# A change to a kernel

A Trainium2 kernel in raw Bass. Each change is traced through the code before it is run; then its result is given, and at the end why.

## The inputs

From the reference program:

~~~python
kernel_name = 'mk_vit_tower_d1_tok_img768_r4_cad461'
~~~

The reference program's inputs, by name, type and shape:

~~~text
x: float32 [64, 3, 96, 96]
L0_tok_ln1_g: float32 [768]
L0_tok_ln1_b: float32 [768]
L0_tok_W_lin: float32 [768, 192]
L0_tok_b_lin: float32 [192]
L0_tok_ln2_g: float32 [192]
L0_tok_ln2_b: float32 [192]
L0_tok_pos_embedding: float32 [1, 37, 192]
L0_tok_cls_token: float32 [1, 1, 192]
L0_attn_Wq: float32 [192, 512]
L0_attn_Wk: float32 [192, 512]
L0_attn_Wv: float32 [192, 768]
L0_attn_Wrk: float32 [32, 512]
L0_attn_r_w_bias: float32 [8, 64]
L0_attn_r_r_bias: float32 [8, 64]
L0_attn_Wo: float32 [768, 192]
L0_attn_bo: float32 [192]
L0_ffn_Wg: float32 [192, 8]
L0_ffn_W1: float32 [8, 192, 768]
L0_ffn_b1: float32 [8, 768]
L0_ffn_W2: float32 [8, 768, 192]
L0_ffn_b2: float32 [8, 192]
~~~

## The kernel

This version passes the check below. Parts that the changes do not touch are left out, as marked.

~~~python
from contextlib import ExitStack
import numpy as np
import concourse.bass as bass
from concourse import mybir
F32 = mybir.dt.float32
BF16 = mybir.dt.bfloat16
FP16 = mybir.dt.float16
F32R = mybir.dt.float32r
I32 = mybir.dt.int32
ALU = mybir.AluOpType
ACT = mybir.ActivationFunctionType
AX = mybir.AxisListType
B, C, IMG, PATCH = 64, 3, 96, 16
NH = IMG // PATCH
D = 192
T = NH * NH + 1
H, K, V, F = 8, 64, 96, 32
R = 2 * T - 1
E, HID = 8, 4 * D
CAP = int(1.25 * B * T * 2 / E)
EPS = 1e-5
IPG = 3
G = IPG * T
NG = -(-B // IPG)
STEPS = NG // 2
ROWS = NG * G
LAST = B * T - (NG - 1) * G
G2 = 2 * G
KD = D // 2
HB = H // 2
# ... lines 31 to 33 left out
SPLIT = 96
PD = C * PATCH * PATCH
PC = PD // 128
XF = NH * PD
TAIL = 4
XW = D + TAIL
NT = -(-CAP // 128)
HALF = CAP // 2
# ... lines 42 to 48 stand in the diff
LEAST = -0.25 - 2.0 ** -24
HALF_ULP = 2.0 ** -25
# ... lines 51 to 69 left out
def build(nc, x, ln1_g, ln1_b, W_lin, b_lin, ln2_g, ln2_b, pos_embedding, cls_token,
          Wq, Wk, Wv, Wrk, r_w_bias, r_r_bias, Wo, bo, Wg, W1, b1, W2, b2,
          c_ident, c_block, c_ind, c_pos, c_iota, c_upper, c_real, c_tok, c_blank, out):
    h_dram = nc.dram_tensor("h_tokens", [ROWS, D], F32).ap()
# ... lines 74 to 76 left out
    with ExitStack() as ctx:
        def sb(name, shape, dt=F32):
            return ctx.enter_context(nc.sbuf_tensor(name, shape, dt))
        phase = ctx.enter_context(ExitStack())
        def early(name, shape, dt=F32):
            return phase.enter_context(nc.sbuf_tensor(name, shape, dt))
        def sem(name):
            return ctx.enter_context(nc.semaphore(name))
        PS = ctx.enter_context(nc.psum_tensor("PS", [128, 8, 512], F32))
        ident = sb("ident", [128, 128])
        eidx = sb("eidx", [128, E])
        h_all = sb("h_all", [G, NG + 2, D])
# ... lines 89 to 95 left out
        wh = early("wh", [128, 3, NQKV], F32R)
        wl = early("wl", [128, 2, NQKV], F32R)
        wide = early("wide", [128, (NH // 2) * XF])
        block = early("block", [G, G])
        ind = early("ind", [G, IPG])
        pos_f = early("pos_f", [F, R])
        iota8 = early("iota8", [G, 2, E])
        upper = early("upper", [G, G])
        real = early("real", [G, NG])
        tok = early("tok", [G, NG])
        ones = early("ones", [128, 128])
        zeros = early("zeros", [128, D])
# ... lines 108 to 111 left out
        cB = early("cB", [128, D])
        g2B = early("g2B", [128, D])
        b2B = early("b2B", [128, D])
        xT = early("xT", [128, 3, G2], F32R)
        wrk = early("wrk", [F, H * K])
        rk = early("rk", [128, HB, R])
        rwb = early("rwb", [128, HB])
        rrb = early("rrb", [128, HB])
        wo = early("wo", [128, HC, D])
        boB = early("boB", [G, D])
        wg = early("wg", [KD, 2, E])
        def carve(memory):
            at = [0]
            def piece(parts, n, dt=F32):
                words = n if dt is F32 else n // 2
                a, at[0] = at[0], at[0] + words
                assert at[0] <= memory.shape[1]
                v = memory[0:parts, a:a + words]
                return v if dt is F32 else v.bitcast(dt)
            return piece
        xv = wide[:, :].rearrange("p (j w f) -> p j w f", j=NH // 2, w=NH)
        piece = carve(wide)
        wraw = piece(128, 3 * NQKV).rearrange("p (b n) -> p b n", b=3)
        piece = carve(wide)
        qw = piece(128, HB * G2).rearrange("p (m n) -> p m n", m=HB)
        qr = piece(128, HB * G2).rearrange("p (m n) -> p m n", m=HB)
        kT = piece(128, HB * G2).rearrange("p (m n) -> p m n", m=HB)
        v_sb = piece(G, 2 * H * V).rearrange("p (g n) -> p g n", g=2)
        rel = piece(G, 2 * H * R).rearrange("p (g n) -> p g n", g=2)
        relw = piece(G, 2 * H * T).rearrange("p (g n) -> p g n", g=2)
        sc = piece(G, 2 * H * T).rearrange("p (g n) -> p g n", g=2)
        pb = piece(G, 2 * H * G).rearrange("p (g n) -> p g n", g=2)
        pT = piece(G, 2 * H * G).rearrange("p (g n) -> p g n", g=2)
        o_sb = piece(G, 2 * H * V).rearrange("p (g n) -> p g n", g=2)
        piece = carve(wide)
        mpb = piece(G, NG * E * WAYS).rearrange("p (g e k) -> p g e k", g=NG, e=E)
        piece(1, 1384)
        mp = piece(G, NG * E).rearrange("p (a b) -> p a b", a=NG)
        piece(1, 2816)
        ab = piece(G, NG * 2 * E, BF16).rearrange("p (a b c) -> p a b c", a=NG, b=2)
        na = piece(G, E)
        posx = piece(G, NG * E).rearrange("p (a b) -> p a b", a=NG)
        posy = piece(G, NG * E).rearrange("p (a b) -> p a b", a=NG)
        pos = piece(G, NG * E).rearrange("p (a b) -> p a b", a=NG)
# ... lines 156 to 167 left out
        rs1 = early("rs1", [128, NH // 2, NH])
# ... lines 169 to 220 left out
        phase.enter_context(narrow_stage)
        narrow = narrow_stage.enter_context(nc.sbuf_tensor("narrow", [128, 60 * D], F32))
# ... lines 223 to 229 stand in the diff
        clsP = piece(64, D)
        piece = carve(narrow)
# ... lines 232 to 259 left out
        s_const = sem("const_loaded")
        s_early = sem("tok_weights_loaded")
        s_x = [[sem(f"x_loaded{j}_{f}") for f in range(2)] for j in range(NH // 2)]
        s_aw = sem("attn_weights_loaded")
# ... lines 264 to 267 left out
        s_rkp = sem("rk_psum")
        s_wc = sem("w_centred")
        s_rk = sem("rk_ready")
        s_xrc = [sem(f"routed_rows_copied{g}") for g in range(2)]
        s_cls = sem("cls_ready")
        s_tT = sem("tok_transposed")
        s_tTa = sem("tok_evac_act")
        s_tz = sem("tok_product")
        s_tze = sem("tok_product_used")
        s_v1 = sem("tok_var1")
        s_r1 = sem("tok_rstd1")
        s_v2 = sem("tok_var2")
        s_r2 = sem("tok_rstd2")
        s_tn = sem("tok_normed")
        s_pos = sem("positions_ready")
        s_hb = sem("h_with_bias")
        s_wsel = sem("routing_weights_ready")
        s_ht = sem("tok_rows_ready")
# ... lines 286 to 292 stand in the diff
        s_xn = sem("ln1_rows")
        s_xTp = sem("xT_psum")
        s_xTh = sem("xT_high")
        s_xT = sem("xT_ready")
        s_qkv = sem("qkv_weights_loaded")
        s_wh = sem("qkv_weights_high")
        s_wl = sem("qkv_weights_low")
        s_qp = sem("q_psum")
# ... lines 301 to 327 left out
        s_xr = [sem(f"ln2_rows{g}") for g in range(2)]
# ... lines 329 to 375 left out
        def bc(ap, shape):
            return ap.to_broadcast(shape)
        def heads(bank, n):
            return PS[0:G, bank:bank + 2, :].rearrange("p a (h t) -> p (a h) t", h=HB)[:, :, 0:n]
# ... lines 380 to 382 left out
            return PS[:, bank:bank + 2, :].rearrange("p a n -> p (a n)")[:, 0:CAP]
# ... lines 384 to 394 stand in the diff
            row = lambda ap: ap.rearrange("(a d) -> a d", a=1)
            sp.dma_start(blin[:, :], row(b_lin)).then_inc(s_early, 16)
# ... lines 397 to 459 stand in the diff
                for g in range(2):
                    base = (2 * s + g) * (IPG * REL_IMG)
                    sp.wait_ge(s_re[g], s + 1)
                    for i in range(IPG):
                        for t0, t1 in ((0, 32), (32, T)):
                            sp.dma_start(rows_of(base + i * REL_IMG + t0 * WIDE, t1 - t0, WIDE),
                                         rel[i * T + t0:i * T + t1, g, :]).then_inc(s_ro[g], 16)
# ... lines 467 to 488 left out
            def load_biases(e, p):
                sp.dma_start(b1s[:, p], b1[bass.ds(e, 1)].rearrange("a p c -> p (a c)")).then_inc(s_eb[p], 16)
                sp.dma_start(b2e[:, p], bc(b2[bass.ds(e, 1)], [128, D])).then_inc(s_eb[p], 16)
# ... lines 492 to 494 left out
            for p0, p1 in ((0, SPLIT), (SPLIT, G)):
                sp.dma_start(og[p0:p1], h_all[p0:p1, 0:NG - 1]).then_inc(s_h2, 16)
            for p0, p1 in ((0, LAST // 16 * 16), (LAST // 16 * 16, LAST)):
                sp.dma_start(sums[(NG - 1) * G + p0:(NG - 1) * G + p1], h_all[p0:p1, NG - 1]).then_inc(s_h2, 16)
# ... lines 499 to 502 left out
            for p0, p1 in ((0, SPLIT), (SPLIT, G)):
                sp.dma_start(xs[p0:p1], xr_all[p0:p1]).then_inc(s_xs, 16)
# ... lines 505 to 528 left out
            sp.dma_start(out.rearrange("(p n) d -> p (n d)", p=64),
                         sums[0:B * T].rearrange("(p n) d -> p (n d)", p=64)).then_inc(s_out, 16)
# ... lines 531 to 533 left out
        def _(pe):
            pe.wait_ge(s_early, 16 * N_EARLY)
# ... lines 536 to 540 left out
            units = [(j, w) for j in range(NH // 2) for w in range(NH)]
# ... lines 542 to 548 stand in the diff
                    last = pe.transpose(PS[:, 2 * (u % 2) + c // 3, 128 * (c % 3):128 * (c % 3) + 128],
                                        xv[:, j, w, 128 * c:128 * c + 128], ident[:, :])
                last.then_inc(s_tT, 1)
            def tok_product(u):
# ... lines 553 to 555 left out
                if u >= 4:
                    pe.wait_ge(s_tze, u - 3)
# ... lines 558 to 560 left out
                last.then_inc(s_tz, 1)
            tok_transpose(0)
            for c in range(PC):
                pe.matmul(PS[:, 7, 0:D], bc(bb1[:, c:c + 1], [128, 128]), W_raw[:, c, :], start=(c == 0), stop=False)
            pe.matmul(PS[:, 7, 0:D], ones[0:1, :], blin[:, :], start=False, stop=True).then_inc(s_brow, 1)
            pe.wait_ge(s_wc, 1)
            for u in range(len(units)):
# ... lines 568 to 580 stand in the diff
                    pe.wait_ge(s_v[1], s)
                for g in range(2):
                    for k in range(2):
                        last = pe.transpose(PS[:, 2, k * G2 + g * G:k * G2 + (g + 1) * G],
                                            xn[:, g, k * 64:k * 64 + 128], ident[0:G, 0:G])
                last.then_inc(s_xTp, 1)
            def project(m2, w0, bank, done):
                for m in (2 * m2, 2 * m2 + 1):
                    for nth, (w, b_) in enumerate(BLOCKS):
                        lhsT = (wh, wl)[w][:, b_, w0 + m * 128:w0 + (m + 1) * 128]
                        last = pe.matmul(PS[:, bank, (m % 2) * G2:(m % 2 + 1) * G2], lhsT, xT[:, b_, :],
                                         start=(nth == 0 and m % 2 == 0), stop=(nth == len(BLOCKS) - 1),
                                         skip_group_check=True)
# ... lines 594 to 658 left out
            def step(s):
                before_ = not is_step(s, 0)
# ... lines 661 to 684 left out
                else:
                    pe.wait_ge(s_rk, 1)
# ... lines 687 to 693 left out
                if before_:
# ... lines 695 to 698 left out
                    pe.wait_ge(s_o[0], s)
# ... lines 700 to 705 stand in the diff
                    outputs_transposed(1)
                if not before_:
                    pe.wait_ge(s_k, 2)
                values(1)
                if before_:
# ... lines 711 to 726 left out
            def last_step():
# ... lines 728 to 762 left out
                for c in range(HC):
                    at = slice(c * G, c * G + T)
# ... lines 765 to 768 left out
                keep_warm(5, 2)
# ... lines 770 to 777 stand in the diff
            step(1)
            with pe.Fori(2, STEPS) as s:
                step(s)
# ... lines 781 to 794 left out
            for n in range(LEVELS):
                pe.wait_ge(s_enough, n + 1)
                pe.matmul(PS[:, 3, 0:1], sums_to[:, n, :], enough[:, n:n + 1], start=(n == 0), stop=True,
                          skip_group_check=True).then_inc(s_dig, 1)
                keep_warm(5 if n < LEVELS - 1 else 0, 1)
            pe.wait_ge(s_thr, LEVELS)
            pe.transpose(PS[0:G, 3, 128:256], bc(last_in[:, :], [128, G]), ident[:, :]).then_inc(s_dig, 1)
# ... lines 802 to 805 left out
            for g in range(NG):
                one = ab[:, g:g + 1, :, :].rearrange("p a c e -> p a (c e)")
                last = pe.matmul(PS[0:G, 7, (g + 1) * width:(NG + 1) * width].rearrange("p (a c) -> p a c", c=width),
                                 onesb[:, :], bc(one, [G, NG - g, width]), start=False, stop=True,
                                 skip_group_check=True)
# ... lines 811 to 859 left out
            def results(e):
# ... lines 861 to 864 left out
                for i in range(NT):
# ... lines 866 to 871 left out
                    for c in range(HC):
# ... lines 873 to 875 left out
                        pe.matmul(PS[0:n, bank, 0:D], hTl[:, c, at], w2hl[:, c, 0, :], start=(c == 0), stop=False,
                                  skip_group_check=True)
# ... lines 878 to 894 left out
        def _(act):
            for u in range(UNITS):
                act.wait_ge(s_tT, u + 1)
                if u >= 2:
# ... lines 899 to 904 stand in the diff
            def queries(s, q, bias, done):
                for m in range(HB):
                    if m % 2 == 0:
                        act.wait_ge(s_qp, s * 2 + m // 2 + 1)
                    last = nc.scalar.activation(q[:, m, :], PS[:, 1 - m // 2, (m % 2) * G2:(m % 2 + 1) * G2],
                                                ACT.Identity, bias=bias[:, m:m + 1], scale=K ** -0.5)
                last.then_inc(done, 1)
            def relative(s, g):
# ... lines 913 to 915 left out
                nc.scalar.copy(rel[:, g, :].rearrange("p (a n) -> p a n", a=2),
                               PS[0:G, (6, 0)[g]:(8, 2)[g], 0:HB * R]).then_inc(s_re[g], 1)
# ... lines 918 to 921 left out
            def values(s, g):
                act.wait_ge(s_vp[g], s + 1)
                nc.scalar.copy(v_sb[:, g, :].rearrange("p (a n) -> p a n", a=2),
                               PS[0:G, 2 * g:2 * g + 2, 0:HB * V]).then_inc(s_v[g], 1)
# ... lines 926 to 931 left out
            def gate_rows(s):
                act.wait_ge(s_xrp, s + 1)
                nc.scalar.copy(xnT[:, :, :].rearrange("p k n -> p (k n)"), PS[0:KD, 3, 0:2 * G2]).then_inc(s_xrT, 1)
# ... lines 935 to 938 left out
            def gap_exp(b_, at):
                act.wait_ge(s_d, b_ + 1)
                nc.scalar.activation(ex[:, at], ex[:, at], ACT.Exp).then_inc(s_e, 1)
            def last_step():
# ... lines 943 to 946 left out
                nc.scalar.activation(pb[0:T, 1, :].rearrange("p (h i t) -> p h i t", h=H, i=IPG)[:, :, 0, :],
                                     sc[0:T, 1, :].rearrange("p (h t) -> p h t", h=H), ACT.Exp).then_inc(s_p[1], 1)
                outputs(s, 0)
                act.wait_ge(s_otp[1], s + 1)
                nc.scalar.copy(oTh[:, 1, :].rearrange("p (a c n) -> p a c n", a=2, c=3)[:, :, :, 0:T],
                               PS[:, 4:6, 0:3 * G].rearrange("p a (c n) -> p a c n", c=3)[:, :, :, 0:T]
                               ).then_inc(s_oth[1], 1)
                gap_exp(0, slice(0, EARLY))
# ... lines 955 to 957 left out
                for a, z in REPEATS_ACT:
# ... lines 959 to 969 stand in the diff
                    probs(s - 1, 0)
                if before_ and not is_step(s, 1):
                    logits(s - 2)
                queries(s, qr, rrb, s_qr)
                queries(s, qw, rwb, s_q)
                if before_:
                    probs(s - 1, 1)
                relative(s, 0)
                relative(s, 1)
                for g in range(2):
                    if before_:
                        outputs(s - 1, g)
                    values(s, g)
                rows_transposed(s + 1)
                if before_:
                    gate_rows(s - 1)
# ... lines 986 to 996 left out
            for n in range(LEVELS):
# ... lines 998 to 1003 left out
                if n == 0:
                    act.wait_ge(s_mp, 4)
                    nc.scalar.copy(ohe[:, :, :, :], oh[:, :, :, :].rearrange("p k g e -> p e k g")).then_inc(s_ohe, 1)
# ... lines 1007 to 1020 left out
            def expert(e, p, i2, first):
# ... lines 1022 to 1024 left out
                for c in range(HC):
                    act.wait_ge(s_hp, e * HC + c + 1)
                    src = PS[:, hidden_bank(c):hidden_bank(c) + 2, 0:HALF]
# ... lines 1028 to 1055 left out
        def _(dve):
            v = nc.vector
            def ch(ins):
                dve.drain()
            v.memset(ones[:, :], 1.0)
            v.memset(zeros[:, :], 0.0).then_inc(s_set, 1)
            v.memset(meanw[:, :], 1.0 / PD).then_inc(s_set, 1)
# ... lines 1063 to 1075 left out
            for n in range(LEVELS):
                v.tensor_scalar(sums_to[:, n, :], same_group[:, :], level_step(n), None, ALU.mult)
                v.tensor_scalar(try_at[:, n:n + 1], part_of[:, 1:2], level_step(n), level_step(n) + LEAST - HALF_ULP,
                                ALU.mult, ALU.add)
            dve.drain()
            v.tensor_copy(thr[:, 0:1], try_at[:, 0:1]).then_inc(s_ktab, 1)
            dve.wait_ge(s_early, 16 * N_EARLY)
            for c in range(PC):
                last = v.tensor_scalar(W_cen[:, c, :], W_raw[:, c, :], g1[:, c:c + 1], None, ALU.mult)
            last.then_inc(s_gw, 1)
# ... lines 1086 to 1092 stand in the diff
                dve.drain()
                for w in range(NH):
                    last = v.bn_aggr(mv1[:, j, w, :], bn1[:, j, w, :, :])
                ch(last)
                v.tensor_scalar(ve1[:, j, :], mv1[:, j, :, 1], EPS, None, ALU.add).then_inc(s_v1, 1)
            dve.wait_ge(s_mean, 1)
            for c in range(PC):
                last = v.tensor_tensor(W_cen[:, c, :], W_cen[:, c, :], PS[:, 6, 0:D], ALU.subtract)
# ... lines 1101 to 1105 left out
            v.tensor_copy(cB[:, :], PS[:, 7, 0:D]).then_inc(s_cb, 1)
            dve.wait_ge(s_cb, 1)
            def ln2_stats(j, f):
                ws = range(f * NF, (f + 1) * NF)
                dve.wait_ge(s_tze, j * NH + (f + 1) * NF)
                for w in ws:
                    last = v.bn_stats(bnt[:, j, w, :], zt[:, j, w, :])
                ch(last)
                for w in ws:
                    last = v.bn_aggr(mvt[:, j, w, :], bnt[:, j, w, :])
                ch(last)
                v.tensor_scalar(vet[:, j, f * NF:(f + 1) * NF], mvt[:, j, f * NF:(f + 1) * NF, 1], EPS, None, ALU.add
                                ).then_inc(s_v2, 1)
            def ln2_rows(j, f):
                dve.wait_ge(s_r2, 2 * j + f + 1)
                for w in range(f * NF, (f + 1) * NF):
# ... lines 1122 to 1157 stand in the diff
                    ch(v.bn_aggr(mv[:, g, :], st[:, :]))
                v.tensor_scalar(ve[:, :], mv[:, :, 1], EPS, None, ALU.add).then_inc(s_va, 1)
            def ln1_rows(s):
                dve.wait_ge(s_ra, s + 1)
                for g in range(2):
                    last = v.tensor_scalar(xn[:, g, :], h_all[:, 2 * s + g, :], mv[:, g, 0:1], rs[:, g:g + 1],
                                           ALU.subtract, ALU.mult)
                last.then_inc(s_xn, 1)
            def rows_low(s):
                dve.wait_ge(s_xTh, s + 1)
                ch(v.tensor_tensor(xT[:, 2, :], PS[:, 2, G2:2 * G2], xT[:, 1, :].bitcast(F32), ALU.subtract))
                v.tensor_tensor(xT[0:64, 1, :], PS[0:64, 2, 0:G2], xT[0:64, 0, :].bitcast(F32),
                                ALU.subtract).then_inc(s_xT, 1)
            def keys(s):
                for m2 in range(2):
                    dve.wait_ge(s_kp, s * 2 + m2 + 1)
                    v.tensor_copy(kT[:, 2 * m2:2 * m2 + 2, :].rearrange("p m n -> p (m n)"),
                                  PS[:, 2 + m2, 0:2 * G2]).then_inc(s_k, 1)
            def softmax(s):
                for g in range(2):
# ... lines 1178 to 1181 left out
                    images = 1 if g and is_step(s, STEPS - 1) else IPG
# ... lines 1183 to 1190 left out
                    v.tensor_tensor(a3, a3, bc(mx[:, g, :].rearrange("p (h a) -> p h a", a=1), [G, H, T]),
                                    ALU.subtract).then_inc(s_sh[g], 1)
            def masked(s):
                for g in range(2):
                    dve.wait_ge(s_ptp[g], s + 1)
                    v.tensor_tensor(pT[:, g, :].rearrange("p (h t) -> p h t", h=H), heads(4 - 2 * g, G),
                                    bc(block[:, :].rearrange("p (a t) -> p a t", a=1), [G, H, G]),
                                    ALU.mult).then_inc(s_pt[g], 1)
# ... lines 1199 to 1231 left out
            def step(s):
                before_ = not is_step(s, 0)
                if before_:
                    softmax(s - 1)
                keys(s)
                if before_:
                    masked(s - 1)
                    outputs_low(s - 1, 0)
                ln1_var(s + 1)
                if before_:
                    outputs_low(s - 1, 1)
                ln1_rows(s + 1)
                if before_:
                    residual(s - 1)
                rows_low(s + 1)
# ... lines 1247 to 1276 left out
            def repeat_prios(a, z):
                v.tensor_copy(mpb[:, a:z], bc(mp[:, a:z, :].rearrange("p g (e a) -> p g e a", a=1),
                                              [G, z - a, E, WAYS])).then_inc(s_mp, 1)
            def last_step():
# ... lines 1281 to 1286 left out
                v.tensor_tensor(pT[:, 0, :].rearrange("p (h t) -> p h t", h=H), heads(4, G),
                                bc(block[:, :].rearrange("p (a t) -> p a t", a=1), [G, H, G]),
                                ALU.mult).then_inc(s_pt[0], 1)
# ... lines 1290 to 1299 left out
                for g, r in ((0, G), (1, T)):
                    dve.wait_ge(s_op[g], s + 1)
                    v.tensor_tensor(o_sb[0:r, g, :].rearrange("p (h t) -> p h t", h=H), heads(4 - 2 * g, V)[0:r],
                                    bc(rinv[0:r, g, :].rearrange("p (h a) -> p h a", a=1), [r, H, V]),
                                    ALU.mult).then_inc(s_o[g], 1)
# ... lines 1305 to 1307 left out
                v.tensor_tensor(part(oTl), PS[:, 4:6, 0:3 * G].rearrange("p a (c n) -> p a c n", c=3)[:, :, :, 0:T],
                                part(oTh).bitcast(F32), ALU.subtract).then_inc(s_ot[1], 1)
# ... lines 1310 to 1318 left out
                choice_weights(1, after)
# ... lines 1320 to 1340 stand in the diff
            last_step()
# ... lines 1342 to 1436 left out
            def results(e, p, i, more):
# ... lines 1438 to 1440 left out
                for n in range(NT):
# ... lines 1442 to 1453 left out
                    for m in (n - 1, n) if n in (1, 3) else (n,):
                        r = tile_rows(m)
                        v.scalar_tensor_tensor(ye[0:r, p, m, :], PS[0:r, 4 + m % 4, 0:D], wsel[0:r, p, m:m + 1],
                                               ye[0:r, p, m, :], ALU.mult, ALU.add).then_inc(s_ye, 1)
# ... lines 1458 to 1475 left out
        def _(pool):
            p_ = nc.gpsimd
# ... lines 1478 to 1482 left out
            p_.iota(slot_no[:, :, :], [[0, E], [128, NT]], base=B * T + 1, channel_multiplier=1,
                    allow_small_or_imprecise_dtypes=True).then_inc(s_iota, 1)
            pool.wait_ge(s_setv, 1)
            def rstd1(j):
                pool.wait_ge(s_v1, j + 1)
                rsqrt(rs1[:, j, :], ve1[:, j, :]).then_inc(s_r1, 1)
            def rstd2(j, f):
                pool.wait_ge(s_v2, 2 * j + f + 1)
# ... lines 1491 to 1527 stand in the diff
            def bias(s):
                pool.wait_ge(s_xn, s + 1)
                hs = h_all[:, bass.ds(2 * s, 2), :]
                p_.tensor_tensor(hs, hs, bc(boB[:, :].rearrange("p (a d) -> p a d", a=1), [G, 2, D]),
                                 ALU.add).then_inc(s_hb, 1)
            def ln2(s):
                for g in range(2):
                    pool.wait_ge(s_vb[g], s + 1)
                    rsqrt(rs2[:, g:g + 1], ve2[:, g:g + 1]).then_inc(s_rb[g], 1)
# ... lines 1537 to 1543 stand in the diff
            with pool.Fori(1, STEPS) as s:
# ... lines 1545 to 1553 left out
            p_.tensor_copy(xr_all[:, :, D + 2], i1[:, :]).then_inc(s_tail, 1)
            p_.memset(xe[:, :, :, :], 0.0).then_inc(s_xe0, 1)
# ... lines 1556 to 1568 left out
            def scatter(e):
# ... lines 1570 to 1573 left out
                if e == E - 1:
                    for n in range(NT):
                        r = tile_rows(n)
                        p_.indirect_dma_start(acc[0:r, n, :], None, sums,
                                              bass.IndirectOffsetOnAxis(ap=gid[0:r, e, n:n + 1], axis=0),
                                              bounds_check=B * T - 1, oob_is_err=False).then_inc(s_one[n], 16)
# ... lines 1580 to 1607 left out
def constants():
    f = np.float32
    r = np.arange(G)
    block = (r[:, None] // T == r[None, :] // T).astype(f)
    ind = (r[:, None] // T == np.arange(IPG)[None, :]).astype(f)
    positions = np.arange(-T + 1, T).astype(f)
# ... lines 1614 to 1646 left out
        args.append(nc.dram_tensor(name, a.shape, mybir.dt.from_np(a.dtype), kind="ExternalInput").ap())
# ... lines 1648 to 1651 left out
~~~

## The check

Each version is built for the chip and then run in the instruction-level simulator with its race detector on. The run must end, and the outputs must be finite and agree with the reference within bounds. A version can fail by a data race, a semaphore race, a deadlock, NaN or inf, wrong values, a read of memory that it has not written, or a refusal by the build. The simulator fills memory that was never written with NaN and refuses most reads of bytes that still belong to an earlier tile. The race detector takes semaphore waits and drains, with what follows from them, as order. Queue order serves between TensorE's matmuls and transposes, except in the row-tile case below; on another engine it does not order a compute instruction's write after an earlier compute instruction's read, whatever the distance. It also counts as data races, when nothing orders them, two engines on one PSUM bank and 32-partition quadrant, reads included; two matmuls from different row tiles of one tiling mode into one bank and quadrant; and two Pool instructions in which different Q7 cores both read or both write the same 16 partitions, the cores being counted from each operand's start partition. A wait on an engine's compute instruction covers its earlier compute instructions. Most reads of SBUF or PSUM bytes last written under another tensor's name are refused, padding included.

## Change 1, to the kernel above

~~~diff
--- before.py
+++ after.py
@@ -42,7 +42,11 @@
 HC = HID // 128
 NQKV = 2 * H * K + H * V
 HIGH_BY_DVE = (1, 3)
-N_EARLY, N_CONST, N_QKV, N_AW = 5, 17, 12, 7
+N_EARLY, N_CONST, N_QKV, N_AW = 5, 16, 12, 14
+CHUNKS = NH
+HALF_B = B // 2
+QKV_PIECES = ((0, 512), (512, 1024), (1024, 1408), (1408, 1792))
+GROUPS_A = 10
 UNITS = NH * NH // 2
 NF = NH // 2
 WAYS, LEVELS = 16, 6
@@ -223,7 +227,7 @@
         piece = carve(narrow)
         W_raw = piece(128, PC * D).rearrange("p (c d) -> p c d", c=PC)
         W_cen = piece(128, PC * D).rearrange("p (c d) -> p c d", c=PC)
-        posB = piece(128, NH * NH // 2 * D).rearrange("p (j n) -> p j n", j=NH // 2)
+        posB = piece(128, NH * NF * D // 2).rearrange("p (c n) -> p c n", c=NH // 2)
         xTt = piece(128, 2 * 6 * 128).rearrange("p (a c n) -> p a c n", a=2, c=6)
         zt = piece(128, UNITS * D).rearrange("p (j w d) -> p j w d", j=NH // 2, w=NH)
         clsB = piece(64, 2 * D).rearrange("p (a d) -> p a d", a=2)
@@ -286,7 +290,7 @@
         s_ht_last = sem("last_tok_rows_ready")
         s_brow = sem("bias_row_psum")
         s_cb = sem("bias_row_copied")
-        s_ho = [sem(f"tok_rows_stored{j}") for j in range(NH // 2)]
+        s_ho = [sem(f"tok_rows_stored{j}") for j in range(2)]
         s_h = sem("h_loaded")
         s_va = sem("ln1_var")
         s_ra = sem("ln1_rstd")
@@ -384,11 +388,15 @@
         blk = ctx.enter_context(nc.Block())
         @blk.sync
         def _(sp):
-            def load_x(j):
-                for f in range(2):
-                    for u in range(2):
-                        sp.dma_start(wide[64 * u:64 * u + 64, j * XF + f * (XF // 2):j * XF + (f + 1) * (XF // 2)],
-                                     x[2 * j + u][:, f * (XF // 2):(f + 1) * (XF // 2)]).then_inc(s_x[j][f], 16)
+            def patches(q):
+                for u in range(2):
+                    for h in range(2):
+                        yield 32 * (2 * u + h), 2 * (q % (CHUNKS // 2)) + u, NF * h
+            def load_x(q):
+                images = slice(q // (CHUNKS // 2) * HALF_B, (q // (CHUNKS // 2) + 1) * HALF_B)
+                for p0, n, w in patches(q):
+                    sp.dma_start(wide[p0:p0 + HALF_B, q * (XF // 2):(q + 1) * (XF // 2)],
+                                 x[n][images, w * PD:(w + NF) * PD]).then_inc(s_x[q // 2][q % 2], 16)
             sp.dma_start(W_raw[:, :, :], W_lin.rearrange("(c p) d -> p c d", p=128)).then_inc(s_early, 16)
             sp.dma_start(g1[:, :], ln1_g).then_inc(s_early, 16)
             sp.dma_start(bb1[:, :], ln1_b).then_inc(s_early, 16)
@@ -397,63 +405,71 @@
             sp.dma_start(ident[:, :], c_ident).then_inc(s_early, 16)
             load_x(0)
             load_x(1)
-            sp.dma_start(block[:, :], c_block).then_inc(s_const, 16)
-            sp.dma_start(ind[:, :], c_ind).then_inc(s_const, 16)
-            sp.dma_start(pos_f[:, :], c_pos).then_inc(s_const, 16)
-            sp.dma_start(iota8[:, :, :], c_iota[0:G]).then_inc(s_const, 16)
-            sp.dma_start(eidx[:, :], c_iota[:, 0, :]).then_inc(s_const, 16)
-            sp.dma_start(upper[:, :], c_upper).then_inc(s_const, 16)
-            sp.dma_start(real[:, :], c_real).then_inc(s_const, 16)
+            load_x(2)
             sp.dma_start(g2B[:, :], bc(row(ln2_g), [128, D])).then_inc(s_const, 16)
             sp.dma_start(b2B[:, :], bc(row(ln2_b), [128, D])).then_inc(s_const, 16)
-            for n in range(NH):
-                src = pos_embedding[0, 1 + n * NH:1 + (n + 1) * NH, :].rearrange("(a t) d -> a (t d)", a=1)
-                sp.dma_start(posB[64 * (n % 2):64 * (n % 2) + 64, n // 2, :],
-                             bc(src, [64, NH * D])).then_inc(s_const, 16)
+            for q in range(CHUNKS // 2):
+                for p0, n, w in patches(q):
+                    src = pos_embedding[0, 1 + n * NH + w:1 + n * NH + w + NF, :].rearrange("(a t) d -> a (t d)", a=1)
+                    sp.dma_start(posB[p0:p0 + HALF_B, q, :], bc(src, [HALF_B, NF * D])).then_inc(s_const, 16)
             sp.dma_start(clsB[:, 0, :], bc(cls_token[0], [64, D])).then_inc(s_const, 16)
             sp.dma_start(clsB[:, 1, :], bc(pos_embedding[0, 0:1, :], [64, D])).then_inc(s_const, 16)
-            load_x(2)
+            load_x(3)
+            load_x(4)
+            load_x(5)
+            sp.dma_start(block[:, :], c_block).then_inc(s_aw, 16)
+            sp.dma_start(ind[:, :], c_ind).then_inc(s_aw, 16)
+            sp.dma_start(pos_f[:, :], c_pos).then_inc(s_aw, 16)
+            sp.dma_start(iota8[:, :, :], c_iota[0:G]).then_inc(s_aw, 16)
+            sp.dma_start(eidx[:, :], c_iota[:, 0, :]).then_inc(s_aw, 16)
+            sp.dma_start(upper[:, :], c_upper).then_inc(s_aw, 16)
+            sp.dma_start(real[:, :], c_real).then_inc(s_aw, 16)
             sp.dma_start(wrk[:, :], Wrk).then_inc(s_aw, 16)
             sp.dma_start(rwb[:, :], r_w_bias).then_inc(s_aw, 16)
             sp.dma_start(rrb[:, :], r_r_bias).then_inc(s_aw, 16)
-            sp.dma_start(wo[:, :, :], Wo.rearrange("(c p) d -> p c d", p=128)).then_inc(s_aw, 16)
             sp.dma_start(boB[:, :], bc(row(bo), [G, D])).then_inc(s_aw, 16)
             sp.dma_start(wg[:, :, :], Wg.rearrange("(k p) n -> p k n", k=2)).then_inc(s_aw, 16)
             sp.dma_start(tok[:, :], c_tok).then_inc(s_aw, 16)
+            hv = h_dram[0:B * T, :].rearrange("(b t) d -> b t d", t=T)
+            hg = h_dram.rearrange("(g p) d -> p g d", p=G)
+            def store_rows(q):
+                images = slice(q // (CHUNKS // 2) * HALF_B, (q // (CHUNKS // 2) + 1) * HALF_B)
+                for p0, n, w in patches(q):
+                    t0 = 1 + n * NH + w
+                    sp.dma_start(hv[images, t0:t0 + NF, :].rearrange("b t d -> b (t d)"),
+                                 zt[p0:p0 + HALF_B, q // 2, q % 2 * NF:q % 2 * NF + NF].rearrange("p t d -> p (t d)")
+                                 ).then_inc(s_ho[q // (CHUNKS // 2)], 16)
+            def load_rows(a, z):
+                sp.dma_start(h_all[0:SPLIT, a:z], hg[0:SPLIT, a:z]).then_inc(s_h, 16)
+                sp.dma_start(h_all[SPLIT:G, a:z], hg[SPLIT:G, a:z]).then_inc(s_h, 16)
+            sp.wait_ge(s_tT, 3 * NH // 2)
+            sp.wait_ge(s_v1, 2)
+            at = 0
+            for W in (Wq, Wk, Wv):
+                n = W.shape[1]
+                for p0, b_, r0, rows_ in ((0, 0, 0, 128), (0, 1, 0, 64), (64, 1, 128, 64), (0, 2, 64, 128)):
+                    sp.dma_start(wraw[p0:p0 + rows_, b_, at:at + n], W[r0:r0 + rows_]).then_inc(s_qkv, 16)
+                at += n
+            sp.wait_ge(s_cls, 1)
+            sp.dma_start(hv[:, 0, :], clsP[:, :]).then_inc(s_ho[0], 16)
             sp.wait_ge(s_set, 1)
+            sp.dma_start(h_dram[B * T:ROWS, :], zeros[0:ROWS - B * T, 0:D]).then_inc(s_ho[0], 16)
+            for q in range(CHUNKS // 2):
+                sp.wait_ge(s_ht, q + 1)
+                store_rows(q)
+            sp.wait_ge(s_ho[0], 16 * (4 * CHUNKS // 2 + 2))
+            load_rows(0, GROUPS_A)
+            sp.wait_ge(s_h, 32)
+            sp.dma_start(wo[:, :, :], Wo.rearrange("(c p) d -> p c d", p=128)).then_inc(s_aw, 16)
             sp.dma_start(sums[B * T:B * T + NT * 128].rearrange("(p n) d -> p n d", p=128),
                          bc(zeros[:, :].rearrange("p (a d) -> p a d", a=1), [128, NT, D])).then_inc(s_h2, 16)
-            hv = h_dram[0:B * T, :].rearrange("(b t) d -> b t d", t=T)
-            for j in range(NH // 2):
-                for f in range(2):
-                    if (j, f) == (NH // 2 - 1, 1):
-                        sp.wait_ge(s_ht_last, 1)
-                    else:
-                        sp.wait_ge(s_ht, 2 * j + f + 1)
-                    for u in range(2):
-                        t0 = 1 + (2 * j + u) * NH + f * NF
-                        sp.dma_start(hv[:, t0:t0 + NF, :].rearrange("b t d -> b (t d)"),
-                                     zt[64 * u:64 * u + 64, j, f * NF:(f + 1) * NF].rearrange("p t d -> p (t d)")
-                                     ).then_inc(s_ho[j], 16)
-                if j == 0:
-                    sp.wait_ge(s_cls, 1)
-                    sp.dma_start(hv[:, 0, :], clsP[:, :]).then_inc(s_ho[0], 16)
-                    sp.dma_start(h_dram[B * T:ROWS, :], zeros[0:ROWS - B * T, 0:D]).then_inc(s_ho[0], 16)
-                    sp.wait_ge(s_tT, 3 * NH // 2)
-                    sp.wait_ge(s_v1, 2)
-                    at = 0
-                    for W in (Wq, Wk, Wv):
-                        n = W.shape[1]
-                        for p0, b_, r0, rows_ in ((0, 0, 0, 128), (0, 1, 0, 64), (64, 1, 128, 64), (0, 2, 64, 128)):
-                            sp.dma_start(wraw[p0:p0 + rows_, b_, at:at + n], W[r0:r0 + rows_]).then_inc(s_qkv, 16)
-                        at += n
-            for j in range(NH // 2):
-                sp.wait_ge(s_ho[j], 96 if j == 0 else 64)
-            hg = h_dram.rearrange("(g p) d -> p g d", p=G)
-            for a, b_ in ((0, 2), (2, NG)):
-                sp.dma_start(h_all[0:SPLIT, a:b_], hg[0:SPLIT, a:b_]).then_inc(s_h, 16)
-                sp.dma_start(h_all[SPLIT:G, a:b_], hg[SPLIT:G, a:b_]).then_inc(s_h, 16)
-                sp.wait_ge(s_h, 32 if a == 0 else 64)
+            for q in range(CHUNKS // 2, CHUNKS - 1):
+                sp.wait_ge(s_ht, q + 1)
+                store_rows(q)
+            sp.wait_ge(s_ht_last, 1)
+            store_rows(CHUNKS - 1)
+            sp.wait_ge(s_ho[1], 16 * 4 * CHUNKS // 2)
+            load_rows(GROUPS_A, NG)
             def rows_of(start, n, pitch):
                 return rel_dram[bass.ds(start, n * pitch)].rearrange("(p w) -> p w", w=pitch)[:, 0:H * R]
             def rel_roundtrip(s):
@@ -542,7 +558,7 @@
             def tok_transpose(u):
                 j, w = units[u]
                 if w % (NH // 2) == 0:
-                    pe.wait_ge(s_x[j][w // (NH // 2)], 32)
+                    pe.wait_ge(s_x[j][w // (NH // 2)], 64)
                 if u >= 2:
                     pe.wait_ge(s_tTa, u - 1)
                 for c in range(PC):
@@ -568,13 +584,6 @@
                 if u + 1 < len(units):
                     tok_transpose(u + 1)
                 tok_product(u)
-            pe.wait_ge(s_tze, UNITS)
-            pe.wait_ge(s_const, 16 * N_CONST)
-            pe.wait_ge(s_aw, 16 * N_AW)
-            for m in range(HB):
-                last = pe.matmul(PS[:, 6, m * R:(m + 1) * R], wrk[:, m * 128:(m + 1) * 128], pos_f[:, :],
-                                 start=(m == 0), stop=(m == HB - 1), skip_group_check=True)
-            last.then_inc(s_rkp, 1)
             def rows_transposed(s):
                 pe.wait_ge(s_xn, s + 1)
                 if not is_step(s, 0):
@@ -700,6 +709,9 @@
                     pe.wait_ge(s_re[0], s + 1)
                     outputs_transposed(0)
                 pe.wait_ge(s_re[1], s + 1)
+                if not before_:
+                    pe.wait_ge(s_wh, 4)
+                    pe.wait_ge(s_wl, 4)
                 values(0)
                 if before_:
                     pe.wait_ge(s_o[1], s)
@@ -770,8 +782,14 @@
                 gate_rows(s)
                 gate(s)
             rows_transposed(0)
-            pe.wait_ge(s_wh, 1)
-            pe.wait_ge(s_wl, 1)
+            pe.wait_ge(s_tze, UNITS - 3)
+            pe.wait_ge(s_aw, 16 * N_AW)
+            for m in range(HB):
+                last = pe.matmul(PS[:, 6, m * R:(m + 1) * R], wrk[:, m * 128:(m + 1) * 128], pos_f[:, :],
+                                 start=(m == 0), stop=(m == HB - 1), skip_group_check=True)
+            last.then_inc(s_rkp, 1)
+            pe.wait_ge(s_wh, 2)
+            pe.wait_ge(s_wl, 2)
             step(0)
             pe.wait_ge(s_woh, 1)
             pe.wait_ge(s_wol, 1)
@@ -899,6 +917,11 @@
                     act.wait_ge(s_tz, u - 1)
                 nc.scalar.copy(xTt[:, u % 2, :, :].rearrange("p (a c) n -> p a (c n)", a=2),
                                PS[:, 2 * (u % 2):2 * (u % 2) + 2, 0:384]).then_inc(s_tTa, 1)
+                if u >= UNITS - NF:
+                    if u == UNITS - NF:
+                        act.wait_ge(s_qkv, 16 * N_QKV)
+                    a, z = QKV_PIECES[u - (UNITS - NF)]
+                    nc.scalar.copy(wh[:, :, a:z], wraw[:, :, a:z]).then_inc(s_wh, 1)
             def rows_transposed(s):
                 act.wait_ge(s_xTp, s + 1)
                 nc.scalar.copy(xT[:, 0:2, :].rearrange("p k n -> p (k n)"), PS[:, 2, 0:2 * G2]).then_inc(s_xTh, 1)
@@ -959,11 +982,11 @@
                     nc.scalar.copy(mpb[:, a:z], bc(mp[:, a:z, :].rearrange("p g (e a) -> p g e a", a=1),
                                                    [G, z - a, E, WAYS])).then_inc(s_mpr, 1)
                 gap_exp(1, slice(EARLY, NG))
-            act.wait_ge(s_qkv, 16 * N_QKV)
-            nc.scalar.copy(wh[:, :, :], wraw[:, :, :]).then_inc(s_wh, 1)
+            rows_transposed(0)
+            a, z = QKV_PIECES[NF]
+            nc.scalar.copy(wh[:, :, a:z], wraw[:, :, a:z]).then_inc(s_wh, 1)
             act.wait_ge(s_aw, 16 * N_AW)
             nc.scalar.copy(woh[:, :, :], wo[:, :, :]).then_inc(s_woh, 1)
-            rows_transposed(0)
             def step(s):
                 before_ = not is_step(s, 0)
                 if before_:
@@ -1086,7 +1109,7 @@
             dve.wait_ge(s_gw, 1)
             def ln1_stats(j, w):
                 if w % (NH // 2) == 0:
-                    dve.wait_ge(s_x[j][w // (NH // 2)], 32)
+                    dve.wait_ge(s_x[j][w // (NH // 2)], 64)
                 for q in range(2):
                     v.bn_stats(bn1[:, j, w, q, :], xv[:, j, w, q * (PD // 2):(q + 1) * (PD // 2)])
             def ln1_end(j):
@@ -1122,36 +1145,6 @@
                     last = v.tensor_scalar(zt[:, j, w, :], zt[:, j, w, :], mvt[:, j, w, 0:1], rst[:, j, w:w + 1],
                                            ALU.subtract, ALU.mult)
                 last.then_inc(s_tn, 1)
-            for j in range(NH // 2):
-                dve.wait_ge(s_r1, j + 1)
-                for w in range(NH):
-                    u = j * NH + w
-                    dve.wait_ge(s_tz, u + 1)
-                    v.scalar_tensor_tensor(zt[:, j, w, :], PS[:, 4 + u % 4, 0:D], rs1[:, j, w:w + 1], cB[:, :],
-                                           ALU.mult, ALU.add).then_inc(s_tze, 1)
-                    if j + 1 < NH // 2:
-                        ln1_stats(j + 1, w)
-                        if w == NH - 1:
-                            ln1_end(j + 1)
-                    if w % NF == NF - 1:
-                        ln2_stats(j, w // NF)
-                    if w % NF == 1 and u >= NF:
-                        ln2_rows((u - NF) // NH, (u - NF) // NF % 2)
-            ln2_rows(NH // 2 - 1, 1)
-            dve.wait_ge(s_pos, NH // 2)
-            dve.wait_ge(s_tn, NH)
-            z3 = zt[:, NH // 2 - 1, NF:]
-            three = lambda b_: bc(b_[:, :].rearrange("p (a d) -> p a d", a=1), [128, NF, D])
-            ch(v.tensor_tensor(z3, z3, three(g2B), ALU.mult))
-            v.tensor_tensor(z3, z3, posB[:, NH // 2 - 1, NF * D:].rearrange("p (w d) -> p w d", w=NF),
-                            ALU.add).then_inc(s_ht_last, 1)
-            dve.wait_ge(s_const, 16 * N_CONST)
-            dve.wait_ge(s_wh, 1)
-            v.tensor_tensor(wl[:, 0, :], wraw[:, 0, :], wh[:, 0, :].bitcast(F32), ALU.subtract)
-            v.tensor_tensor(wl[64:128, 1, :], wraw[64:128, 2, :], wh[64:128, 2, :].bitcast(F32),
-                            ALU.subtract).then_inc(s_wl, 1)
-            dve.wait_ge(s_rkp, 1)
-            v.tensor_copy(rk[:, :, :].rearrange("p m r -> p (m r)"), PS[:, 6, 0:HB * R]).then_inc(s_rk, 1)
             def ln1_var(s):
                 for g in range(2):
                     ch(v.bn_stats(st[:, :], h_all[:, 2 * s + g, :]))
@@ -1320,21 +1313,59 @@
                 member_prios(after)
                 dve.wait_ge(s_mp, 4)
                 repeat_prios(EARLY, NG)
-            dve.wait_ge(s_h, 32)
-            ln1_var(0)
-            ln1_rows(0)
+            def qkv_low(n):
+                dve.wait_ge(s_wh, n + 1)
+                a, z = QKV_PIECES[n]
+                v.tensor_tensor(wl[:, 0, a:z], wraw[:, 0, a:z], wh[:, 0, a:z].bitcast(F32), ALU.subtract)
+                v.tensor_tensor(wl[64:128, 1, a:z], wraw[64:128, 2, a:z], wh[64:128, 2, a:z].bitcast(F32),
+                                ALU.subtract).then_inc(s_wl, 1)
+            for j in range(NH // 2):
+                dve.wait_ge(s_r1, j + 1)
+                for w in range(NH):
+                    u = j * NH + w
+                    dve.wait_ge(s_tz, u + 1)
+                    v.scalar_tensor_tensor(zt[:, j, w, :], PS[:, 4 + u % 4, 0:D], rs1[:, j, w:w + 1], cB[:, :],
+                                           ALU.mult, ALU.add).then_inc(s_tze, 1)
+                    if j + 1 < NH // 2:
+                        ln1_stats(j + 1, w)
+                        if w == NH - 1:
+                            ln1_end(j + 1)
+                    if w % NF == NF - 1:
+                        ln2_stats(j, w // NF)
+                    if w % NF == 1 and u >= NF:
+                        ln2_rows((u - NF) // NH, (u - NF) // NF % 2)
+                    if u == UNITS - 3:
+                        dve.wait_ge(s_h, 32)
+                        ln1_var(0)
+                    if u == UNITS - 2:
+                        ln1_rows(0)
+                        qkv_low(0)
+                    if u == UNITS - 1:
+                        qkv_low(1)
             rows_low(0)
+            dve.wait_ge(s_rkp, 1)
+            v.tensor_copy(rk[:, :, :].rearrange("p m r -> p (m r)"), PS[:, 6, 0:HB * R]).then_inc(s_rk, 1)
+            qkv_low(2)
+            qkv_low(3)
+            ln2_rows(NH // 2 - 1, 1)
+            dve.wait_ge(s_pos, NH // 2)
+            dve.wait_ge(s_tn, NH)
+            z3 = zt[:, NH // 2 - 1, NF:]
+            three = lambda b_: bc(b_[:, :].rearrange("p (a d) -> p a d", a=1), [128, NF, D])
+            ch(v.tensor_tensor(z3, z3, three(g2B), ALU.mult))
+            v.tensor_tensor(z3, z3, posB[:, NH // 2 - 1, :].rearrange("p (w d) -> p w d", w=NF),
+                            ALU.add).then_inc(s_ht_last, 1)
+            dve.wait_ge(s_aw, 16 * N_AW)
             dve.wait_ge(s_woh, 1)
             v.tensor_tensor(wol[:, :, :], wo[:, :, :], woh[:, :, :].bitcast(F32), ALU.subtract).then_inc(s_wol, 1)
+            step(0)
             dve.wait_ge(s_h, 64)
-            dve.wait_ge(s_aw, 16 * N_AW)
             v.tensor_copy(upperb[:, :], upper[:, :])
             ch(v.tensor_scalar(tokp[:, :], tok[:, :], float(FOLD), None, ALU.is_ge))
             ch(v.scalar_tensor_tensor(tokc[:, :], tok[:, :], 2.0, tokp[:, :], ALU.mult, ALU.mult))
             ch(v.scalar_tensor_tensor(tokc[:, :], tokp[:, :], FOLD - 2.0, tokc[:, :], ALU.mult, ALU.subtract))
             ch(v.tensor_tensor(tokc[:, :], tokc[:, :], tok[:, :], ALU.add))
             ch(v.scalar_tensor_tensor(tokc[:, :], tokc[:, :], 1.0, real[:, :], ALU.add, ALU.mult))
-            step(0)
             step(1)
             with dve.Fori(2, STEPS) as s:
                 step(s)
@@ -1491,37 +1522,17 @@
                 rsqrt(rst[:, j, f * NF:(f + 1) * NF], vet[:, j, f * NF:(f + 1) * NF]).then_inc(s_r2, 1)
             def rows(b_, n):
                 return bc(b_[:, :].rearrange("p (a d) -> p a d", a=1), [128, n, D])
-            def positions(j):
-                pv = posB[:, j, :].rearrange("p (w d) -> p w d", w=NH)
-                p_.tensor_tensor(pv, pv, rows(b2B, NH), ALU.add).then_inc(s_pos, 1)
-            def finish(j, f):
-                pool.wait_ge(s_tn, 2 * j + f + 1)
-                pool.wait_ge(s_pos, j + 1)
-                zh = zt[:, j, f * NF:(f + 1) * NF]
+            def positions(c):
+                pv = posB[:, c, :].rearrange("p (w d) -> p w d", w=NF)
+                p_.tensor_tensor(pv, pv, rows(b2B, NF), ALU.add).then_inc(s_pos, 1)
+            def finish(q):
+                pool.wait_ge(s_tn, q + 1)
+                pool.wait_ge(s_pos, q % (CHUNKS // 2) + 1)
+                zh = zt[:, q // 2, q % 2 * NF:q % 2 * NF + NF]
                 p_.tensor_tensor(zh, zh, rows(g2B, NF), ALU.mult)
                 pool.drain()
-                p_.tensor_tensor(zh, zh, posB[:, j, f * NF * D:(f + 1) * NF * D].rearrange("p (w d) -> p w d", w=NF),
+                p_.tensor_tensor(zh, zh, posB[:, q % (CHUNKS // 2), :].rearrange("p (w d) -> p w d", w=NF),
                                  ALU.add).then_inc(s_ht, 1)
-            rstd1(0)
-            rstd2(0, 0)
-            rstd1(1)
-            rstd2(0, 1)
-            pool.wait_ge(s_const, 16 * N_CONST)
-            p_.tensor_tensor(clsP[:, :], clsB[:, 0, :], clsB[:, 1, :], ALU.add).then_inc(s_cls, 1)
-            positions(0)
-            finish(0, 0)
-            finish(0, 1)
-            rstd2(1, 0)
-            positions(1)
-            finish(1, 0)
-            rstd1(2)
-            rstd2(1, 1)
-            finish(1, 1)
-            positions(2)
-            rstd2(2, 0)
-            finish(2, 0)
-            rstd2(2, 1)
-            pool.wait_ge(s_aw, 16 * N_AW)
             def ln1(s):
                 pool.wait_ge(s_va, s + 1)
                 rsqrt(rs[:, :], ve[:, :]).then_inc(s_ra, 1)
@@ -1537,7 +1548,27 @@
                 for g in range(2):
                     pool.wait_ge(s_xr[g], s + 1)
                     p_.tensor_copy(xr_all[0:G, 2 * s + g, 0:D], xn2[:, g, :]).then_inc(s_xrc[g], 1)
+            rstd1(0)
+            rstd2(0, 0)
+            pool.wait_ge(s_const, 16 * N_CONST)
+            p_.tensor_tensor(clsP[:, :], clsB[:, 0, :], clsB[:, 1, :], ALU.add).then_inc(s_cls, 1)
+            positions(0)
+            rstd1(1)
+            finish(0)
+            rstd2(0, 1)
+            positions(1)
+            finish(1)
+            rstd2(1, 0)
+            positions(2)
+            finish(2)
+            rstd1(2)
+            rstd2(1, 1)
+            finish(3)
+            rstd2(2, 0)
             ln1(0)
+            finish(4)
+            rstd2(2, 1)
+            pool.wait_ge(s_aw, 16 * N_AW)
             bias(0)
             ln1(1)
             bias(1)
~~~

### Trace

1. The hunks, in order.
- Constants: N_CONST 16, N_AW 14, CHUNKS 6, HALF_B 32, QKV_PIECES cutting 1792 columns at 512, 1024 and 1408, GROUPS_A 10.
- posB becomes [128, 3, 576]; s_ho becomes two semaphores.
- sp: x arrives in six chunks of four 32-partition DMAs, constants move to s_aw, Wq/Wk/Wv loads move earlier, rows are stored per chunk, and h_all is loaded as groups 0 to 9, then the rest.
- PE: chunk wait 64; the rk matmuls (bank 6) move after rows_transposed(0); waits s_wh/s_wl 2 before step(0) and 4 before values(0).
- ACT: wh is copied in four pieces, three inside the token loop.
- DVE: the token loop moves below the helpers; qkv_low(n) makes wl in pieces; step(0) precedes the s_h 64 wait.
- Pool: positions/finish go by chunk; ln1(0) is moved between finishes.

2. Counts. s_const: g2B and b2B 2, posB 3·4 = 12, clsB 2, total 16. s_aw: block to real 7; wrk, rwb, rrb, boB, wg, tok 6; wo 1, total 14. s_qkv: 3·4 = 12. Each s_x[j][f] gets 4·16 = 64, which both waiters ask for. s_ho[0]: 12 stores + cls + zeros = 14, and the wait is 16·(12+2); s_ho[1]: 12. All agree.

3. Chunk indices. Chunk q fills wide columns q·2304, which is j = q//2, w from 3·(q%2). Partitions 32·(2u+h) hold patch row 2·(q%3)+u, patches 3h to 3h+2, of image half q//3. store_rows uses the same patches(q), and posB[:, q%3] matches. 6·3·192//2 = 1728 = 3·576, so the shape holds. The last chunk on DVE uses posB index 2 = 5%3. This closes.

4. Does loading only groups 0 to 9 after s_ho[0] read rows not yet stored? Rows 0 to 1109; half 0 holds images 0 to 31, rows 0 to 1183. The cls rows are in s_ho[0] too. DVE's step(0) reads groups 2 and 3 through ln1_var(1), so s_h 32 covers it. Closed.

5. Does the new mid-loop wait on s_h deadlock? DVE stops at u = 15 for s_h 32, needing finish(0) to finish(2), thus s_tn 3. ln2_rows run at u = 4, 7, 10, 13, 16, so s_tn is 3 at u = 10. Pool's finish(2) follows; rstd1(2) needs s_v1 3, given at u = 11; rstd2(1,1) needs s_v2 4, also u = 11; finish(3) needs u = 13; rstd2(2,0) needs u = 14. ln1(0) then needs s_va from u = 15, and DVE at u = 16 finds s_r2 5 and waits s_ra 1. ACT at u = 15 waits s_qkv 192, whose loads wait only for s_tT 9 and s_v1 2. No cycle; closed.

6. Do the wraw loads overwrite x still in use? wraw spans wide words 0 to 5375; xv j = 0 is 0 to 4607 and j = 1, w = 0 ends at 5375. s_tT 9 covers the transposes of units 0 to 8, s_v1 2 the DVE statistics of j = 1. Closed by those two waits.

7. PSUM. rk goes into bank 6. Product banks are 4+u%4, so bank 6 is last used by u = 14, and `pe.wait_ge(s_tze, UNITS - 3)` waits for 15 evacuations. rows_transposed(0) writes bank 2, which ACT reads for u = 17. tok_product(17) comes earlier on PE and uses xTt made by that copy; its wait is in a left-out line that the change leaves alone. Nothing printed fails there.

8. The wl pieces. Previously PE waited for the whole of wh and wl before step(0). Now it waits `s_wh, 2` and `s_wl, 2`, covering columns 0 to 1023, which is Wq and Wk. values(0) waits for 4, covering 1024 to 1791. As operands wh and wl are therefore ready when used.

9. But that removed wait also guarded the source. Is wraw dead when step(0) writes over it? Both views begin with a fresh `carve(wide)`. wraw[:, 0, c] is word c. qw = 888 words (HB·G2 = 4·222) at 0 to 887; qr at 888 to 1775; kT at 1776 to 2663; v_sb from 2664. So qr covers wraw[:, 0, 888:1776] on all 128 partitions, overlapping piece 2 (1024 to 1407) and most of piece 3 (1408 to 1791).

10. Who still reads those words? ACT's own copy of piece 3, and DVE after the loop: rows_low(0), the rk copy, then `qkv_low(2)` and `qkv_low(3)`, each reading `wraw[:, 0, a:z]`. Who writes? ACT in step(0) begins, before_ being false, with `queries(s, qr, rrb, s_qr)`, whose only wait is `act.wait_ge(s_qp, s * 2 + m // 2 + 1)`. Its output for m = 1 is words 1110 to 1331, inside piece 2; m = 2 and 3 reach 1775, inside piece 3.

11. Is there a chain from qkv_low(3), or even qkv_low(2), to that write? s_qp comes from PE's q projection. Printed PE waits before step(0) are s_xn, s_tze 15, s_aw, s_wh 2 and s_wl 2. xT needs s_xT, given in rows_low(0), before the late pieces. s_rk, too, is given before qkv_low(2), so a wait on it would not cover them. s_wl 4 is awaited only ahead of values(0), after the relative stage. ACT's own preceding waits, s_xTp and s_aw, say nothing of those reads. Part of PE's step (lines 661 to 684) is left out; the printed waits place wl's completion only at values(0), and s_k comes from DVE's step(0), with keys printed as awaited later.

12. Could timing keep them apart? ACT does wh piece 3 and the woh copy first, yet no semaphore ties those to DVE finishing. The Trainium skill's overview states that engines run in parallel and synchronize only through semaphores. DVE's subtraction reads and ACT's qr writes are thus unordered accesses to the same SBUF bytes, and the race detector judges order, not time.

13. Two other overlays: kT is written by DVE after qkv_low(3), on the same engine, whose own WAR order rests on intervening waits; v_sb is written after s_vp, behind s_wl 4. These are secondary.

14. Forecast: counts, chunk geometry and the wait graph hold. The fault is the weakened guard on wraw: ACT's qr write in step(0) against DVE's qkv_low(2) and (3) reads, unordered on every schedule by the printed lines. A data race report is expected first; if the timing really overlapped badly, wrong values would be the sequel.

Verdict before the run: it fails with a data race (chance of passing: 10 in 100).

### Result

The version failed with a data race.

~~~text
RaceCondition: Single-core race (core 0)
WRITE(wide) without proper synchronization with prior op READ(wide) which is DVE instruction #192, but this WRITE is only synchronized with DVE instructions through #190.
Prior Instruction I-3070 : DVE TensorTensor wait:S[qkv_weights_high]>=3 out=[dt.float32r@wl_set+1024:[[3584, 128], [1, 384]]] in=[dt.float32@wide_set+1024:[[13824, 128], [1, 384]], dt.float32@wh_set+1024:[[5376, 128], [1, 384]]] op=AluOpType.subtract 
Current Instruction I-2406 : ACT Activation wait:S[q_psum]>=1 out=[dt.float32@wide_set+888:[[13824, 128], [1, 222]]] in=[dt.float32@PS_set+512:[[4096, 128], [1, 222]], dt.float32@rrb_set:[[4, 128], [1, 1]], 0.125, 0] func=ActivationFunctionType.Identity 
~~~

## Trying a fix

Steps 9 to 11 found it. I-3070 is `qkv_low(2)` reading wide from 1024, DVE #192; I-2406 writes qr, m = 0, words 888 to 1109, ordered only through #190. ACT needs `s_wl` 4 before step(0); waiting there also protects rel while leaving PE's projections early.

~~~diff
--- before.py
+++ after.py
@@ -988,4 +988,5 @@
             act.wait_ge(s_aw, 16 * N_AW)
             nc.scalar.copy(woh[:, :, :], wo[:, :, :]).then_inc(s_woh, 1)
+            act.wait_ge(s_wl, 4)
             def step(s):
                 before_ = not is_step(s, 0)
~~~

The fourth `s_wl` increment follows every DVE read of wraw, and through `s_wh` ACT's own reads. DVE reaches it using rkp and wh signals issued before the new wait, so no cycle forms. kT is written behind the drain in `ch`. The remaining risk is a later race that this one hid: step(0) now runs before `s_h` 64, and overlays of narrow stand in left-out lines. Chance of passing: 70 in 100.

The patched version passed the check.

The run confirms that ordering ACT behind the fourth `s_wl` increment removes the reported race and brings no deadlock; the patched version was not run on a chip. The patch cures the fault. It gives up ACT's `step(0)` writes beside `qkv_low(2)` and `qkv_low(3)`; PE's early start remains. Raising PE's wait before `step(0)` to 4 would also order them, but hold back its projections.

## Why change 1 failed

The deciding rule, from the check and the message, is that a write needs a chain of semaphores or drains after an earlier read of the same bytes by another engine; outside TensorE, queue order does not serve even for a compute instruction's write after an earlier compute instruction's read on the same engine. In the earlier kernel `pe.wait_ge(s_wl, 1)` followed the whole subtraction, so `s_qp` carried that order to ACT.

A chip is exposed too: the Trainium skill's overview calls unsynced concurrent access a real hazard, and `wl` could be built from overwritten weights (not run).

The trace in hindsight. The forecast was right. Steps 9 and 11 decided it and hold: the carve arithmetic, then the missing chain from `qkv_low` to `queries`.

Step 10 leaves out the write that the message names: `qr` at m = 0 meets piece 2 at words 1024 to 1109. Step 13 leaves out `rel`, words 4200 to 5367, which overlaps the block 2 reads of `qkv_low(2)` and `qkv_low(3)`, 4608 to 5375. That pair was not reported, and ACT's wait in the patched version orders it as well.

Step 11 rested partly on left-out PE lines; the message settles that doubt. Step 7 also leans on unprinted lines. Step 13 leaves the `kT` order open; the drain in `ch` after `qkv_low(3)` supplies it on DVE.

To carry over. When a whole-buffer wait is split into pieces so that a consumer can start early, check not only that its operands are ready but that each write to a later buffer carved over the source is ordered behind every piece's read of the bytes it overwrites. `qw`, at words 0 to 887, meets only pieces 0 and 1 and need not wait for the last two.
